# A change to a kernel

A Trainium2 kernel in raw Bass. Each change is traced through the code before it is run; then its result is given, and at the end why.

## The inputs

From the reference program:

~~~python
kernel_name = 'mk_hybrid_d1_jaxref_r8_621e21'
~~~

The reference program's inputs, by name, type and shape:

~~~text
L0_attn_a_q: float32 [4, 1024, 128]
L0_attn_a_w_qs: float32 [128, 1024]
L0_attn_a_w_ks: float32 [128, 1024]
L0_attn_a_w_vs: float32 [128, 1024]
L0_attn_a_w_rel_pos_k: float32 [192, 1024]
L0_attn_a_rel_embed_bias: float32 [1, 8, 1, 128]
L0_attn_a_rel_pos_bias: float32 [1, 8, 1, 128]
L0_attn_a_w_out: float32 [1024, 128]
L0_attn_a_b_out: float32 [128]
L0_attn_b_Wq: float32 [128, 128]
L0_attn_b_bq: float32 [128]
L0_attn_b_Wk: float32 [128, 8]
L0_attn_b_bk: float32 [8]
L0_attn_b_Wv: float32 [128, 8]
L0_attn_b_bv: float32 [8]
L0_attn_b_Wo: float32 [128, 128]
L0_attn_b_bo: float32 [128]
L0_ffn_Wg: float32 [8, 128]
L0_ffn_W1: float32 [8, 512, 128]
L0_ffn_b1: float32 [8, 512]
L0_ffn_Wo: float32 [128, 256]
L0_ffn_bo: float32 [128]
~~~

## The kernel

This version passes the check below. Parts that the changes do not touch are left out, as marked.

~~~python
import collections
import math
from contextlib import ExitStack
import numpy as np
import concourse.bass as bass
from concourse import mybir
from concourse.alu_op_type import AluOpType as ALU
F32 = mybir.dt.float32
F32R = mybir.dt.float32r
U32 = mybir.dt.uint32
I32 = mybir.dt.int32
ACT = mybir.ActivationFunctionType
AX = mybir.AxisListType.X
B, L, D = 4, 1024, 128
NT = B * L // 128
H, DK = 8, 128
NF = 96
E, FH = 8, 256
HB, DB = 16, 8
EPS_LN = 1e-5
EPS_TOPK = 1e-9
RW = 1152
NSP = 9
NP = 7
LATENCY = {"PE": 200, "ACT": 120, "DVE": 150, "POOL": 120, "DMA": 0}
SLACK = 4000.0
NEG = -1e30
NTI = H * NT
NQ = NTI // 4
NFT, NFL = 75, 64
NDUP = 128 - NFT
NFB = NFT + NFL - NDUP
NHC = B * H
LN_ORDER = [(0, 0), (0, 1), (1, 0), (0, 2), (1, 1), (0, 3), (1, 2), (1, 3), (2, 0), (2, 1), (3, 0), (2, 2), (3, 1), (2, 3),
            (3, 2), (3, 3)]
PARTS = ((0, 1), (2,), (3,)), ((0, 1), (2,))
PT = [[2 * L // 128 * len(p) + E - 1 for p in parts] for parts in PARTS]
PG = [[(t + 3) // 4 for t in row] for row in PT]
PP = [[(t + 1) // 2 for t in row] for row in PT]
MT = PT[0][0] + 1
ROWS = list(range(NT)), [n for k in range(8) for n in (3 * k, 3 * k + 1, 3 * k + 2, 24 + k)]
SC = float(DK) ** -0.5
SIGNALS = (
    "const b_masked w1_sub m_const "
    "d_rw d_rr d_w d_tab    d_late  d_bias d_wo  d_zero d_wb    d_out "
    "ln_t g_mm prod_mm u_mm ga_mm r_mm s_mm t_mm pv_mm out_mm xt_mm "
    "m_rmm m_tr m_mm m_ftr m_pmm m_dmm b_pmm b_vmm b_mmm b_nmt b_smm b_pvmm b_ot0 b_ot1 b_at b_omm "
    "ln_sd g_exp wg_hi ws_hi wc_hi tab_hi u_hi ga_hi xn_hi nat_hi "
    "r_act p_exp p_hi o_hi m_xhi m_sig m_wsum m_thi m_dsig w1_hi  b_whi  b_y b_yh b_keys b_exp b_os b_ahi "
    "dve_step ln_var ln_xn xn_lo nat_lo wg_lo w_mixed ws_lo wc_lo tab_lo x_bias "
    "u_lo ga_lo o_lo r_dve s_add p_lo r_inv x_add x_fin g_lg g_sub g_done "
    "m_hot m_rk m_map m_xd m_slot m_xlo m_gate m_dgate m_dsum m_sum m_tlo m_out w1_lo  b_wlo  b_init b_y2 b_vals b_max "
    "b_nm b_q2 b_ao0 b_ao1 b_alo b_out "
).split()
def splits(p):
    return lambda b, bank: [("ln_stats", p, b), ("ln_total", p, b), ("ln_scale", p, b, 0), ("ln_turn", p, b, 0, bank),
                            ("ln_scale", p, b, 1), ("ln_turn", p, b, 1, bank)]
def gates(g, b):
    return [(u, g, b) for u in ("gt_logits", "gt_best", "gt_place", "gt_share", "gt_combine")]
def ln_rank(p, b):
    return LN_ORDER.index((p, b))
def at(counts, f, part):
    return sum(counts[0]) * f + sum(counts[f][:part])
def part_of(f, n):
    return [n // 8 in p for p in PARTS[f]].index(True)
def rank(f, n):
    return NT * f + ROWS[f].index(n)
def place(f, b):
    part = part_of(f, 8 * b)
    return [("m_rank", f, b)] + ([("m_slot", f, part)] if b == PARTS[f][part][-1] else [])
def disp(f, part):
    return [("m_disp", f, n) for b in PARTS[f][part] for n in range(8 * b, 8 * b + 8)]
def plan_a():
    ln = splits(0)(0, 6)
    p = [("mix", 0), ("load", 1)] + ln[:3] + [("table", 0), ln[3], ("prod", 0, 7), ln[4], ("table", 1), ln[5]]
    p += [("u", 0, 0, 2), ("u", 0, 1, 3), ("copy", 0), ("g", 0, 4)]
    for t in range(3):
        p += [("r", t, 0), ("r", t, 1), ("r", t, 2), ("rout", t)]
        if t:
            p.append(("rin", t - 1))
# ... lines 81 to 148 left out
def last_norm(f):
    ln, gate = splits(2 * f + 1)(B - 1, 7), gates(f, B - 1)
    return [ln[:2], ln[2:3], ln[3:5], ln[5:], gate[:2], gate[2:4], gate[4:]]
def slot_pairs(f, first):
    groups = [(part, g) for part in range(len(PARTS[f])) for g in range(PG[f][part])]
    r, p = [], [("m_turn", f, 0, 0, 6), ("m_load", f, 0, 2)]
    for k, (part, g) in enumerate(groups):
        if k + 1 < len(groups):
            p.append(("m_turn", f, *groups[k + 1], 6))
            if k + 3 < len(groups):
                p.append(("m_load", f, *groups[k + 3]))
        for n in range(2 * g, min(2 * g + 2, PP[f][part])):
            j = len(r)
            r.append(p + [("m_mm", f, part, n, 2 * (j % 3 if j < first else j % 2)), ("m_store", f, part, n)])
            p = []
    return r
def back(f, k, fin, proj):
    r = [("m_sum", f, ROWS[f][k])] if k < NT and (f == 0 or ROWS[f][k] < 24) else []
    return r + [(u, f, ROWS[f][i], bank) for u, i, bank in (("m_fin", k - 1, fin), ("m_proj", k - 2, proj)) if 0 <= i < NT]
# ... lines 168 to 174 left out
    first, every = last[0] + 5, 1.1
    p, nb, early = [], 0, list(more[:6])
    for j, units in enumerate(slot_pairs(f, first)):
# ... lines 178 to 181 left out
        if nb > 10 and early:
            p.append(early.pop(0))
    p += [("m_gath", f, n) for n in range(8 * B - 8, 8 * B)]
    rest = [u for n in range(nb, NT + 2) for u in back(f, n, 3 + n % 2, 5)]
    rest.insert(len(rest) // 2, ("m_bias", f, B - 1))
    return p + spread(early + more[6:], rest + [("b_zero", 1)])
def plan_last():
    f, side = 1, dict(enumerate(last_norm(1) + [[("m_weigh",)]]))
    side.setdefault(10, []).append(("m_bias", 1, B - 1))
    side.setdefault(14, []).append(("m_bias", 1, 2))
    for part in range(2):
        side.setdefault(sum(PP[f][:part + 1]) - 1, []).extend(("m_gath", f, n) for b in PARTS[f][part] for n in range(8 * b, 8 * b + 8))
    first, p, k = PP[f][0] + 3, [], 0
    pairs = slot_pairs(f, first)
    def step(k, turn):
        r = [("m_dense", 24 + k // 4, k % 4, 2 * (turn % 2))] if k < NT else []
        return r + back(f, k, 7 - 3 * (k % 2), 5)
    turn = first
    for j, units in enumerate(pairs):
        if j >= first:
            units = [(*u[:4], 2 * (turn % 2)) if u[0] == "m_mm" else u for u in units]
            turn += 1
        p += units + side.pop(j, [])
        if j >= first:
            p += step(k, turn)
            k, turn = k + 1, turn + 1
    while k < NT + 2:
        p += step(k, turn)
        k, turn = k + 1, turn + 1
    return p
def spread(many, few, start=0):
    r, at = list(many[:start]), 0
    rest = many[start:]
    for i, m in enumerate(rest):
        r.append(m)
        upto = len(few) * (i + 1) // len(rest)
        r += few[at:upto]
        at = upto
    return r
def plan_b():
    def first(b):
        keys = [[("b_keys", b, half, q) for q in range(4)] for half in range(2)]
        return [("b_in", b, 4, 0), ("b_in", b, 4, 1), ("b_in2", b, 4, 0), ("b_in2", b, 4, 1)] + keys[0] + [
            ("b_in", b, 0, 0), ("b_in", b, 0, 1), ("b_in2", b, 0, 0), ("b_in2", b, 0, 1)] + keys[1] + [("b_vals", b)]
    def maxima(n):
        b, g = n // 4, n % 4
        return [("b_max", b, g, I, q, part) for I in range(7, -1, -1) for q in range(4) for part in range(1 + I // 4)]
    def heads(n):
        b, g = n // 4, n % 4
        return [(u, b, g, half) for u in ("b_in", "b_in2") for half in range(2)] if g else first(b) if b else []
    def shifts(n):
        return [("b_shift", n // 4, n % 4)] + [("b_shift2", n // 4, n % 4, half) for half in range(2)]
    def scores(n):
        b, g = n // 4, n % 4
        r, prev = [], []
        for ch in range(2):
            for J in range(4 * ch + 3, -1, -1):
                r += [("b_s", b, g, ch, J, q) for q in range(3)] + prev + [("b_s", b, g, ch, J, 3)]
                prev = [("b_pv", b, g, ch, J)] + ([("b_norm", b, g, ch)] if J == 0 else [])
        return r, prev
    def beside(b):
        r = (splits(3)(b - 1, 7) + gates(1, b - 1) + place(1, b - 1) if b else [])
        return r + (splits(2)(b + 1, 7) + [("xb_bias", b + 1)] if b + 1 < B else [("m_bias", 1, c) for c in PARTS[1][0]])
    lines, due = {}, {}
    def line(name, units, start, end):
        for i, u in enumerate(units):
            lines.setdefault(name, []).append(u)
            due[u] = start + (end - start) * (i + 0.5) / len(units)
# ... lines 250 to 345 left out
    def idle(u):
        f, here, lost = dict(free), {}, 0.0
        for i, (e, ns, need, make) in enumerate(steps(u)):
            ready = max([here.get(k, at_.get(k, 0.0)) for k in need] + [0.0])
            start = f["POOL"] if e == "DMA" else max(f[e], ready)
            if e == "PE" or i == 0 and e == "DVE":
                lost += start - f[e]
            f[e] = start + ns
            for k in make:
                here[k] = f[e] + LATENCY[e]
        return lost, f, here
# ... lines 357 to 381 left out
        _, f, here = idle(u)
# ... lines 383 to 391 left out
def mm3(e, out, lh, ll, rh, rl):
    e.matmul(out, lh, rh, start=True, stop=False)
    e.matmul(out, lh, rl, start=False, stop=False)
    return e.matmul(out, ll, rh, start=False, stop=True)
def over(ap, *pairs):
    return bass.AP(ap.tensor, ap.offset, [ap.ap[0], *[list(q) for q in pairs]])
class Program:
    def __init__(self, nc, dram):
        self.nc, self.dr = nc, dram
        self.ctx = ExitStack()
        with self.ctx as ctx:
            self.S = {n: ctx.enter_context(nc.semaphore(n)) for n in SIGNALS}
            self.d_x = [ctx.enter_context(nc.semaphore(f"d_x{b}")) for b in range(2)]
            self.d_rout = [ctx.enter_context(nc.semaphore(f"d_rout{i}")) for i in range(4)]
            self.d_rin = [ctx.enter_context(nc.semaphore(f"d_rin{i}")) for i in range(NSP)]
            self.d_copy = [ctx.enter_context(nc.semaphore(f"d_copy{i}")) for i in range(2)]
            self.d_spill = [ctx.enter_context(nc.semaphore(f"d_spill{i}")) for i in range(3)]
            self.d_fetch = [ctx.enter_context(nc.semaphore(f"d_fetch{i}")) for i in range(3)]
            self.d_w1 = [ctx.enter_context(nc.semaphore(f"d_w1_{k}")) for k in range(2)]
            self.memory()
            self.d_scat = [ctx.enter_context(nc.semaphore(f"d_scat{i}")) for i in range(2)]
            self.d_xs = [ctx.enter_context(nc.semaphore(f"d_xs{i}")) for i in range(2)]
            self.d_scat_last = ctx.enter_context(nc.semaphore("d_scat_last"))
            self.d_gs = [ctx.enter_context(nc.semaphore(f"d_gs{i}")) for i in range(4)]
            self.d_gath = [ctx.enter_context(nc.semaphore(f"d_gath{i}")) for i in range(NP)]
# ... lines 417 to 424 left out
    def memory(self):
        nc = self.nc
        keep = lambda n, s, d=F32: self.ctx.enter_context(nc.sbuf_tensor(n, s, d))
        self.ps = self.ctx.enter_context(nc.psum_tensor("ps", [128, 8, 512], F32))
# ... lines 429 to 444 left out
        with ExitStack() as c:
            st = lambda n, s, d=F32: c.enter_context(nc.sbuf_tensor("a_" + n, s, d))
# ... lines 447 to 449 left out
        with ExitStack() as c:
            self.w1st, self.w1r = (c.enter_context(nc.sbuf_tensor("a_" + n, [128, 2, 512], F32)) for n in ("w1st", "w1r"))
        self.share = []
        for skip in (3712, 2048):
            with ExitStack() as c:
                c.enter_context(nc.sbuf_tensor(f"a_skip{skip}", [128, skip], F32))
                self.share.append(c.enter_context(nc.sbuf_tensor(f"a_share{skip}", [128, 512], F32)))
        sb = lambda n, s, d=F32: self.ctx.enter_context(nc.sbuf_tensor("m_" + n, s, d))
# ... lines 458 to 462 left out
        self.tmp, self.rk = sb("tmp", [128, 320]), sb("rk", [128, B, 72])
# ... lines 464 to 468 left out
        self.xsd = [nc.dram_tensor(f"xsd{i}", (PT[0][i] * 128, 128), F32, kind="Internal").ap() for i in range(3)]
        self.gsd = [nc.dram_tensor(f"gsd{i}", (PT[0][i] * 128, FH), F32, kind="Internal").ap() for i in range(3)]
        with ExitStack() as c:
            sb = lambda n, s, d=F32: c.enter_context(nc.sbuf_tensor("a_" + n, s, d))
# ... lines 473 to 488 left out
            self.wsp = nc.dram_tensor("wsp", (H, 128, 1024), F32, kind="Internal").ap()
            self.rdr = nc.dram_tensor("rdr", (2, 512), F32, kind="Internal").ap()
            self.scr = nc.dram_tensor("scr", (4, 128, RW), F32, kind="Internal").ap()
# ... lines 492 to 494 left out
        sb = lambda n, s, d=F32: self.ctx.enter_context(nc.sbuf_tensor("r_" + n, s, d))
# ... lines 496 to 512 left out
        self.gg, self.sig, self.acc, self.th, self.tl = [], [], [], [], []
        self.gb = self.P[:, :, :].rearrange("p s (k n) -> p s k n", k=2)
        for f in range(2):
            with ExitStack() as c:
                buf = lambda n, s, d=F32: c.enter_context(nc.sbuf_tensor(f"m_{n}{f}", s, d))
                self.gg.append(buf("gg", [128, 4, 2, FH]))
                self.sig.append(buf("sig", [128, 3, 2, FH]))
                self.acc.append(buf("acc", [128, 2, FH]))
                self.th.append(buf("th", [128, 2, FH], F32R))
                self.tl.append(buf("tl", [128, 2, FH], F32R))
                if f == 0:
                    self.xn8 = buf("xn", [128, 8, 128])
                else:
                    self.dsig, self.dacc = buf("dsig", [128, 2, 2, FH]), buf("dacc", [128, 2, FH])
            self.K.append(sb(f"K{1 - f}", [128, 4, L], F32R))
            self.Q.append(sb(f"Q{1 - f}", [128, 4, L], F32R))
        self.K.reverse()
        self.Q.reverse()
    def bottom_row(self, e, out, name, sem, cs):
        v = self.dr[name][:, cs]
        e.dma_start(out[0:127, :], bass.AP(v.tensor, v.offset, [[0, 127], [1, cs.stop - cs.start]])).then_inc(sem, 16)
        e.dma_start(out[127:128, :], v[1:2, :]).then_inc(sem, 16)
    def sync(self, e):
        S, dr = self.S, self.dr
        xin = dr["q"].rearrange("(n p) d -> p n d", p=128)
        def weight_loads(h):
            hs = slice(128 * h, 128 * h + 128)
            for k, name in enumerate(("wq_t", "wk_t", "wv_t")):
                e.dma_start(self.wst[:, k, :], dr[name][hs, :]).then_inc(S["d_w"], 16)
            e.dma_start(self.gst[:, :, :], dr["wrel_t"][hs, :].rearrange("j (a f) -> j a f", a=2)).then_inc(S["d_w"], 16)
            e.dma_start(self.wx[:, 512:640], dr["w_out"][hs, :]).then_inc(S["d_w"], 16)
# ... lines 544 to 605 left out
        for plan in self.plans[1:]:
            for u in plan:
                if u[0] == "m_load":
                    self.load_rows(e, u)
                elif u[0] == "m_store":
# ... lines 611 to 613 left out
                    if f and part == 0 and n == 0:
                        e.wait_ge(S["m_sum"], NT)
                    rows = self.gsd[part][256 * n:256 * n + 128 * k, :].rearrange("(k p) d -> p k d", p=128)
                    e.dma_start(rows, self.gg[f][:, i % 4, 0:k, :]).then_inc(self.d_gs[i % 4], 16)
        xo = dr["out"].rearrange("(n p) d -> p n d", p=128)
        for b in range(B):
            e.wait_ge(S["m_out"], max(rank(1, n) for n in range(8 * b, 8 * b + 8)) + 1)
            e.dma_start(xo[:, 8 * b:8 * b + 8, :], self.x[:, 8 * b:8 * b + 8, :]).then_inc(S["d_out"], 16)
        e.wait_ge(S["d_out"], 16 * B)
    def load_rows(self, e, u):
        S = self.S
        _, f, part, g = u
# ... lines 626 to 636 left out
    def first_attention_done(self, e):
        S = self.S
        e.wait_ge(S["x_fin"], 2 * B)
        e.wait_ge(S["g_done"], B - 1)
        e.wait_ge(S["out_mm"], NQ)
        e.wait_ge(S["g_mm"], B - 1)
        e.wait_ge(S["g_exp"], B - 1)
        for t in range(NTI - 4, NTI):
            e.wait_ge(self.d_rout[t % 4], 16 * (t // 4 + 1))
    def gpsimd(self, e):
        S = self.S
# ... lines 648 to 686 left out
        for u in self.plans[1]:
# ... lines 688 to 706 left out
            elif u[0] == "b_zero":
                if u[1]:
                    e.wait_ge(S["m_ftr"], NT)
                    e.wait_ge(S["m_pmm"], NT)
                e.memset(self.K[u[1]][:, :, :].bitcast(F32), 0.0).then_inc(S["const"], 1)
            else:
# ... lines 713 to 715 left out
    def gpsimd_routed(self, e, u):
        S = self.S
        if u[0] == "m_disp":
# ... lines 719 to 732 left out
            for k in range(2):
                e.indirect_dma_start(self.xsd[part], bass.IndirectOffsetOnAxis(self.slot[:, k, n:n + 1], 0), rows,
                                     None).then_inc(sem, 16)
        elif u[0] == "m_gath":
            _, f, n = u
            i, part = NT * f + n, part_of(f, n)
            if n == 8 * PARTS[f][part][0]:
                end = at(PP, f, part + 1)
                for p in range(end - 4, end):
                    e.wait_ge(self.d_gs[p % 4], 16 * (p // 4 + 1))
            if i == 0:
                e.wait_ge(S["b_wlo"], 1)
            if i >= NP:
                e.wait_ge(S["m_sum"], rank(*divmod(i - NP, NT)) + 1 if n >= NP or f == 0 else NT)
            for k in range(2):
                e.indirect_dma_start(self.gb[:, i % NP, k, :], None, self.gsd[part],
                                     bass.IndirectOffsetOnAxis(self.slot[:, k, n:n + 1], 0)).then_inc(self.d_gath[i % NP], 16)
    def tensor(self, e):
        self.bank_free = {}
        self.expert = [e.alloc_register(f"expert{i}") for i in range(16)]
        self.tensor_attention_a(e)
        self.tensor_attention_b(e)
        for u in self.plans[2]:
            self.tensor_side(e, u)
    def tensor_side(self, e, u):
        S, ps, free = self.S, self.ps, self.bank_free
# ... lines 759 to 785 left out
    def rows_of(self, p, b, half):
        return self.xn8[:, 4 * half:4 * half + 4, :] if p == 1 and b == B - 1 else self.xn[:, :, :]
    def tensor_routed(self, e, u):
        S, ps, free = self.S, self.ps, self.bank_free
        if u[0] == "m_rank":
            _, f, b = u
            r = B * f + b + 1
            if r == 1:
                e.wait_ge(S["m_const"], 4)
            e.wait_ge(S["m_hot"], r)
            e.wait_ge(*free[7])
            e.matmul(ps[:, 7, 0:72], self.upper[:, :], self.both[:, :, :].rearrange("p n e -> p (n e)"), start=True, stop=False)
# ... lines 798 to 821 left out
                e.wait_ge(S["m_xlo"], at(PG, f, part) + n // 2 + 1)
            for t in range(2 * n, min(2 * n + 2, PT[f][part])):
                hb, cs = ps[:, bank + t % 2, :], slice(128 * (t % 4), 128 * (t % 4) + 128)
                e.wait_ge(*free[bank + t % 2])
                k = e.snap(self.expert[t % 16], min_val=0, max_val=E - 1)
                wh, wl = (w[:, bass.ds(k, 1), :].rearrange("p k n -> p (k n)") for w in (self.Wh, self.Wl))
                e.matmul(hb, self.sxh[:, s, cs], wh, start=True, stop=False)
                e.matmul(hb, self.sxh[:, s, cs], wl, start=False, stop=False)
                m = e.matmul(hb, self.sxl[:, s, cs], wh, start=False, stop=True)
                free[bank + t % 2] = S["m_gate"], i + 1
            m.then_inc(S["m_mm"], 1)
        elif u[0] == "m_dense":
            _, n, k, bank = u
            i, cs = 4 * (n - 24) + k, slice(L + 128 * (n - 24), L + 128 * (n - 24) + 128)
            if i == 0:
                e.wait_ge(S["xn_lo"], 2 * ln_rank(3, B - 1) + 2)
            for t in range(2):
                e.wait_ge(*free[bank + t])
                m = mm3(e, ps[:, bank + t, :], self.xh[:, cs], self.xl[:, cs], self.Wh[:, 2 * k + t, :], self.Wl[:, 2 * k + t, :])
                free[bank + t] = S["m_dgate"], i + 1
            m.then_inc(S["m_dmm"], 1)
        elif u[0] == "m_fin":
            _, f, n, bank = u
            i = rank(f, n)
            e.wait_ge(S["m_sum"], i + 1)
            e.wait_ge(*free[bank])
            acc = self.dacc[:, n % 2, :] if f and n >= 24 else self.acc[f][:, i % 2, :]
            for k in range(2):
                m = e.transpose(ps[:, bank, 128 * k:128 * k + 128], acc[:, 128 * k:128 * k + 128], self.ident[:, :])
            m.then_inc(S["m_ftr"], 1)
            free[bank] = S["m_tlo"], i + 1
        elif u[0] == "m_proj":
            _, f, n, bank = u
            i = rank(f, n)
            e.wait_ge(S["m_tlo"], i + 1)
            if i == 0:
                e.wait_ge(S["w1_lo"], E + 1)
            e.wait_ge(*free[bank])
            yb = ps[:, bank, 0:128]
# ... lines 861 to 867 left out
    def tensor_attention_a(self, e):
        S, ps, free = self.S, self.ps, self.bank_free
        xh, xl, ident = self.xh, self.xl, self.ident
        for u in self.plans[0]:
# ... lines 872 to 952 left out
            elif u[0] == "pv":
# ... lines 954 to 961 left out
                OB = ps[:, 6, :]
# ... lines 963 to 985 left out
    def tensor_attention_b(self, e):
        S, ps, free = self.S, self.ps, self.bank_free
# ... lines 988 to 990 left out
        for u in self.plans[1]:
            if u[0] == "b_in":
# ... lines 993 to 1000 left out
                nin += 1
                mm3(e, ps[:, 7, :], self.bwh[:, g, :], self.bwl[:, g, :], xh[:, cs], xl[:, cs]).then_inc(S["b_pmm"], 1)
                free[7] = S["b_y"], nin
            elif u[0] == "b_vals":
# ... lines 1005 to 1091 left out
    def scalar(self, e):
        self.scalar_attention_a(e)
        self.scalar_attention_b(e)
        for u in self.plans[2]:
            self.scalar_side(e, u)
    def scalar_side(self, e, u):
        S, ps = self.S, self.ps
# ... lines 1099 to 1101 left out
        elif u[0] == "ln_turn":
# ... lines 1103 to 1107 left out
            elif p == 2 and half == 0:
                e.wait_ge(S["g_mm"], b + 3)
            e.activation(self.xh[:, cs], ps[:, bank, :], ACT.Copy).then_inc(S["xn_hi"], 1)
            if p == 0:
                if b >= 2:
                    e.wait_ge(S["pv_mm"], 128 * (b - 1))
                e.activation(self.nath[:, b % 2, 4 * half:4 * half + 4, :], self.xn[:, :, :], ACT.Copy).then_inc(S["nat_hi"], 1)
        elif u[0] == "gt_place":
            _, g, b = u
# ... lines 1117 to 1119 left out
        elif u[0] == "m_turn":
# ... lines 1121 to 1123 left out
            if i >= 2:
                e.wait_ge(S["m_mm"], self.pairs_until(i - 2))
            e.activation(self.sxh[:, i % 2, 0:w], ps[:, bank, 0:w], ACT.Copy).then_inc(S["m_xhi"], 1)
        elif u[0] == "m_mm":
            _, f, part, n, bank = u
            i, k = at(PP, f, part) + n, min(2, PT[f][part] - 2 * n)
            if i == 0:
                self.first_attention_done(e)
            e.wait_ge(S["m_mm"], i + 1)
            if i >= 3:
                e.wait_ge(S["m_gate"], i - 2)
            e.activation(self.sig[f][:, i % 3, 0:k, :], ps[:, bank:bank + k, FH:512], ACT.Tanh, scale=0.5).then_inc(S["m_sig"], 1)
        elif u[0] == "m_dense":
            _, n, k, bank = u
            i = 4 * (n - 24) + k
            e.wait_ge(S["m_dmm"], i + 1)
            if i >= 2:
                if i % 4 == 1:
                    e.wait_ge(S["m_sum"], rank(1, n - 1) + 1)
                else:
                    e.wait_ge(S["m_dsum"], 3 * ((i - 2) // 4) + (i - 2) % 4 + 1)
            e.activation(self.dsig[:, i % 2, :, :], ps[:, bank:bank + 2, FH:512], ACT.Tanh, scale=0.5).then_inc(S["m_dsig"], 1)
        elif u[0] == "m_sum":
            _, f, n = u
            i = rank(f, n)
            k = NT * f + n
            e.wait_ge(self.d_gath[k % NP], 32 * (k // NP + 1))
            if i >= 2:
                e.wait_ge(S["m_ftr"], i - 1)
            e.activation(self.acc[f][:, i % 2, :], self.gb[:, k % NP, 0, :], ACT.Copy,
                         scale=self.pw[:, n, 0:1]).then_inc(S["m_wsum"], 1)
        elif u[0] == "m_fin":
            _, f, n, bank = u
            i = rank(f, n)
            e.wait_ge(S["m_ftr"], i + 1)
            if i >= 2:
                e.wait_ge(S["m_pmm"], i - 1)
            e.activation(self.th[f][:, i % 2, :], ps[:, bank, 0:FH], ACT.Copy).then_inc(S["m_thi"], 1)
    def pairs_until(self, group):
        f, g = divmod(group, sum(PG[0]))
        part = [g < sum(PG[f][:p + 1]) for p in range(3)].index(True)
        return at(PP, f, part) + min(2 * (g - sum(PG[f][:part])) + 2, PP[f][part])
    def scalar_weights(self, e, h):
        S = self.S
        if h:
            e.wait_ge(S["prod_mm"], h)
        e.wait_ge(S["w_mixed"], h + 1)
        e.activation(self.wsh[:, :], self.wx[:, :], ACT.Copy).then_inc(S["ws_hi"], 1)
    def scalar_attention_a(self, e):
        S, ps = self.S, self.ps
# ... lines 1174 to 1178 left out
        for u in self.plans[0]:
# ... lines 1180 to 1184 left out
            elif u[0] == "route":
                e.wait_ge(S["wg_lo"], 1)
                e.activation(self.wgh[:, :], self.wgs[:, :], ACT.Copy).then_inc(S["wg_hi"], 1)
            elif u[0] == "w1":
                k = u[1]
                if k < E:
                    e.wait_ge(S["w1_sub"], k + 1)
                    e.activation(self.Wh[:, k, :], self.w1st[:, k % 2, :], ACT.Copy).then_inc(S["w1_hi"], 1)
                else:
                    e.wait_ge(S["d_wo"], 16)
                    e.activation(self.oh[:, :, :].rearrange("p k d -> p (k d)"), self.w1st[:, k % 2, 0:256],
                                 ACT.Copy).then_inc(S["w1_hi"], 1)
            elif u[0] == "table":
                k, n = u[1], (128, NFB)[u[1]]
                e.wait_ge(S["d_tab"], 48)
                e.activation(self.cut[k], self.raw[k], ACT.Copy, scale=self.tmask[0:n, 2 * k:2 * k + 1]).then_inc(S["tab_hi"], 1)
            elif u[0] == "mix":
                self.scalar_weights(e, u[1])
            elif u[0] == "prod":
                _, h, bank = u
                e.wait_ge(S["prod_mm"], h + 1)
                if h >= 3:
                    e.wait_ge(self.d_spill[h % 3], 16 * (h // 3))
                e.activation(self.wc[:, h % 3, 0, :], ps[:, bank, :], ACT.Copy).then_inc(S["wc_hi"], 1)
            elif u[0] == "u":
                _, qd, side, bank = u
                e.wait_ge(S["u_mm"], 2 * qd + side + 1)
                e.activation(self.ua[:, qd % 2, side, :], ps[:, bank, :], ACT.Copy).then_inc(S["u_hi"], 1)
            elif u[0] == "g":
                _, qd, bank = u
                e.wait_ge(S["ga_mm"], qd + 1)
                e.activation(self.gah[:, qd % 2, :], ps[:, bank, :], ACT.Copy).then_inc(S["ga_hi"], 1)
            elif u[0] == "r" and u[2] != 1:
                _, t, k = u
# ... lines 1219 to 1221 left out
                e.activation(self.rt[:, t % 2, 384 * k:384 * k + 384], ps[:, (3 * t + k) % 2, 0:384],
                             ACT.Copy).then_inc(S["r_act"], 1)
            elif u[0] == "exp":
                t = u[1]
# ... lines 1226 to 1231 left out
            elif u[0] == "t":
                n = 8 * u[1] + u[2]
                e.wait_ge(S["t_mm"], n + 1)
                if n >= 2:
                    e.wait_ge(S["pv_mm"], n - 1)
                e.activation(self.Ph[:, n % 2, :], ps[:, 4 + n % 2, :], ACT.Copy).then_inc(S["p_hi"], 1)
            elif u[0] == "pv" and u[2] == 7:
                qd = u[1]
                e.wait_ge(S["pv_mm"], 8 * qd + 8)
                if qd:
                    e.wait_ge(S["out_mm"], qd)
                e.activation(self.osh[:, :], ps[:, 6, :], ACT.Copy).then_inc(S["o_hi"], 1)
    def scalar_attention_b(self, e):
        S, ps = self.S, self.ps
        nin = nst = 0
        for u in self.plans[1]:
            if u[0] == "b_prepare":
                e.wait_ge(S["d_wb"], 64)
                e.activation(self.bwh[:, :, :], self.pst, ACT.Copy).then_inc(S["b_whi"], 1)
                e.wait_ge(S["d_wb"], 64)
                e.activation(self.bvh[:, :], self.wvst[:, :], ACT.Copy).then_inc(S["b_whi"], 1)
            elif u[0] == "b_in":
                g, k = u[2], nin % 2
# ... lines 1255 to 1257 left out
                e.activation(self.y[:, k, :], ps[:, 7, :], ACT.Identity, bias=self.bq[:, g:g + 1],
                             scale=DB ** -0.5 if g < 4 else 1.0).then_inc(S["b_y"], 1)
                nin += 1
                e.wait_ge(S["b_y"], nin)
                e.activation(self.yh[:, k, :], self.y[:, k, :], ACT.Copy).then_inc(S["b_yh"], 1)
            elif u[0] == "b_keys":
                _, b, half, q = u
# ... lines 1265 to 1271 left out
                e.activation(self.K[b % 2][32 * q:32 * q + 32, q, os], self.yk[32 * q:32 * q + 32, half, :],
                             ACT.Copy).then_inc(S["b_keys"], 1)
            elif u[0] == "b_s":
                _, b, g, ch, J, q = u
# ... lines 1276 to 1278 left out
                if nst > NP and (nst - 1 - NP) % 4 == 0:
                    e.wait_ge(S["b_pvmm"], (nst - 1 - NP) // 4 + 1)
                elif nst == 1:
                    e.wait_ge(S["b_wlo"], 1)
                    e.wait_ge(S["m_sum"], NT)
                e.activation(self.P[:, pt, off:512], ps[:, bank, off:512], ACT.Exp).then_inc(S["b_exp"], 1)
            elif u[0] == "b_norm":
                _, b, g, ch = u
                e.wait_ge(S["b_pvmm"], 12 * (4 * b + g) + (4 if ch == 0 else 12))
                if 4 * b + g:
                    e.wait_ge(S[("b_ot0", "b_ot1")[ch]], 4 * b + g)
                e.activation(self.os_[:, ch, :], ps[:, 6, :], ACT.Copy).then_inc(S["b_os"], 1)
            elif u[0] == "b_out":
                _, b, half = u
                e.wait_ge(S["b_at"], 2 * b + half + 1)
                e.activation(self.ah[:, half, :], ps[:, 7, :], ACT.Copy).then_inc(S["b_ahi"], 1)
            else:
                self.scalar_side(e, u)
    def vector(self, e):
        self.steps = 0
        self.vector_attention_a(e)
        self.vector_attention_b(e)
        for u in self.plans[2]:
            self.vector_side(e, u)
    def step(self, i):
        i.then_inc(self.S["dve_step"], 1)
        self.steps += 1
    def vector_side(self, e, u):
        S, ps, x = self.S, self.ps, self.x
        if u[0] == "ln_stats":
            _, p, b = u
            if p == 0:
                e.wait_ge(self.d_x[min(b, 1)], 48 if b else 16)
            elif p == 1:
                e.wait_ge(S["x_fin"], 2 * b + 2)
# ... lines 1314 to 1320 left out
        elif u[0] == "ln_total":
# ... lines 1322 to 1326 left out
            e.wait_ge(S["dve_step"], self.steps)
            e.tensor_scalar(self.ve[:, :], mv[:, :, 1], EPS_LN, None, ALU.add).then_inc(S["ln_var"], 1)
        elif u[0] == "ln_scale":
            _, p, b, half = u
# ... lines 1331 to 1349 left out
        elif u[0] == "ln_turn":
            _, p, b, half, bank = u
            cs = slice(L * (b % 2) + 512 * half, L * (b % 2) + 512 * half + 512)
            e.wait_ge(S["xn_hi"], 2 * ln_rank(p, b) + half + 1)
            e.tensor_tensor(self.xl[:, cs], ps[:, bank, :], self.xh[:, cs].bitcast(F32), ALU.subtract).then_inc(S["xn_lo"], 1)
            if p == 0:
                ks = slice(4 * half, 4 * half + 4)
# ... lines 1357 to 1395 left out
        elif u[0] == "gt_combine":
# ... lines 1397 to 1406 left out
            if g:
                e.wait_ge(S["m_sum"], NT)
            for k in range(2):
                i = e.tensor_tensor(self.hot[:, k, ns, :], over(self.iota[:, :], (0, 8), (1, E)),
                                    over(self.if8[:, :, k], (2, 8), (0, E)), ALU.is_equal)
            self.step(i)
            e.tensor_scalar(self.pw[:, ns, :], self.pv2[:, :, :], 0.5, None, ALU.mult)
            e.tensor_tensor(self.csum[:, ns], self.pv2[:, :, 0], self.pv2[:, :, 1], ALU.add).then_inc(S["g_done"], 1)
            e.wait_ge(S["dve_step"], self.steps)
            e.tensor_tensor(self.both[:, 0:8, :], self.hot[:, 0, ns, :], self.hot[:, 1, ns, :], ALU.add).then_inc(S["m_hot"], 1)
        else:
            self.vector_routed(e, u)
    def vector_routed(self, e, u):
        S, ps, x = self.S, self.ps, self.x
        if u[0] == "m_rank":
            _, f, b = u
            e.wait_ge(S["m_rmm"], B * f + b + 1)
            e.tensor_copy(self.rk[:, b, :], ps[:, 7, 0:72]).then_inc(S["m_rk"], 1)
        elif u[0] == "m_slot":
            _, f, part = u
# ... lines 1427 to 1458 left out
            if f:
                e.wait_ge(S["m_mm"], at(PP, f, 0))
                e.wait_ge(S["m_sum"], NT * f)
            e.tensor_scalar(self.mapi[:, part, :], self.mapf[:, :], float(E - 1), None, ALU.min).then_inc(S["m_map"], 1)
            for k in range(2):
                for b in bs:
# ... lines 1465 to 1472 left out
        elif u[0] == "m_disp":
# ... lines 1474 to 1479 left out
            e.tensor_scalar(self.xd[:, i % 2, 0:127], x[:, n, 0:127], self.mv[:, 1 + b, n % 8, 0:1], self.rs[:, 1 + b, n % 8:n % 8 + 1],
                            ALU.subtract, ALU.mult).then_inc(S["m_xd"], 1)
        elif u[0] == "m_bias":
            _, f, b = u
# ... lines 1484 to 1498 left out
        elif u[0] == "m_mm":
# ... lines 1500 to 1502 left out
            if i >= 4:
                e.wait_ge(self.d_gs[i % 4], 16 * (i // 4))
            e.scalar_tensor_tensor(self.gg[f][:, i % 4, 0:k, :], self.sig[f][:, i % 3, 0:k, :], 1.0, ps[:, bank:bank + k, 0:FH],
                                   ALU.add, ALU.mult).then_inc(S["m_gate"], 1)
        elif u[0] == "m_weigh":
            ns, parts = slice(8 * B - 8, 8 * B), [self.tmp[:, 64 * k:64 * k + 64].rearrange("p (n e) -> p n e", e=E) for k in range(2)]
            e.wait_ge(S["dve_step"], self.steps)
            e.wait_ge(S["g_done"], 2 * B)
            for k in range(2):
                i = e.tensor_tensor(parts[k], self.hot[:, k, ns, :], over(self.pw[:, 8 * B - 8, k:k + 1], (2, 8), (0, E)), ALU.mult)
            self.step(i)
            e.wait_ge(S["dve_step"], self.steps)
            self.step(e.tensor_tensor(self.rk[:, B - 1, 0:64].rearrange("p (n e) -> p n e", e=E), parts[0], parts[1], ALU.add))
        elif u[0] == "m_dense":
            _, n, k, bank = u
            i = 4 * (n - 24) + k
            g, acc = self.dsig[:, i % 2, :, :], self.dacc[:, n % 2, :]
            e.wait_ge(S["m_dsig"], i + 1)
            e.scalar_tensor_tensor(g, g, 1.0, ps[:, bank:bank + 2, 0:FH], ALU.add, ALU.mult).then_inc(S["m_dgate"], 1)
            e.wait_ge(S["m_dgate"], i + 1)
            if k:
                e.wait_ge(S["m_dsum"], 3 * (n - 24) + k)
            else:
                e.wait_ge(S["dve_step"], self.steps)
                if n >= 26:
                    e.wait_ge(S["m_ftr"], rank(1, n - 2) + 1)
            for t in range(2):
                w = self.rk[:, B - 1, 8 * (n - 24) + 2 * k + t:8 * (n - 24) + 2 * k + t + 1]
                if k + t == 0:
                    m = e.tensor_scalar(acc, g[:, t, :], w, None, ALU.mult)
                else:
                    m = e.scalar_tensor_tensor(acc, g[:, t, :], w, acc, ALU.mult, ALU.add)
                if t == 0:
                    self.step(m)
                    e.wait_ge(S["dve_step"], self.steps)
            m.then_inc(S["m_sum" if k == 3 else "m_dsum"], 1)
        elif u[0] == "m_sum":
            _, f, n = u
            i = rank(f, n)
            e.wait_ge(S["m_wsum"], NT * f + n + 1)
            acc = self.acc[f][:, i % 2, :]
            e.scalar_tensor_tensor(acc, self.gb[:, (NT * f + n) % NP, 1, :], self.pw[:, n, 1:2], acc, ALU.mult, ALU.add).then_inc(S["m_sum"], 1)
        elif u[0] == "m_fin":
            _, f, n, bank = u
            i = rank(f, n)
            e.wait_ge(S["m_thi"], i + 1)
            e.tensor_tensor(self.tl[f][:, i % 2, :], ps[:, bank, 0:FH], self.th[f][:, i % 2, :].bitcast(F32),
                            ALU.subtract).then_inc(S["m_tlo"], 1)
        elif u[0] == "m_proj":
            _, f, n, bank = u
            e.wait_ge(S["dve_step"], self.steps)
            e.wait_ge(S["m_pmm"], rank(f, n) + 1)
            e.tensor_tensor(x[:, n, :], ps[:, bank, 0:128], x[:, n, :], ALU.add).then_inc(S["m_out"], 1)
    def vector_weights(self, e, h):
        S = self.S
# ... lines 1558 to 1582 left out
    def vector_attention_a(self, e):
        S, ps, x = self.S, self.ps, self.x
        for u in self.plans[0]:
            if u[0][0:3] in ("ln_", "gt_") or u[0][0:2] == "m_":
                self.vector_side(e, u)
            elif u[0] == "x_bias":
# ... lines 1589 to 1591 left out
                xs = x[:, 8 * b:8 * b + 8, :]
                e.tensor_tensor(xs, xs, over(self.bo[:, :], (0, 8), (1, 128)), ALU.add).then_inc(S["x_bias"], 1)
            elif u[0] == "route":
                e.wait_ge(S["d_late"], 80)
# ... lines 1596 to 1609 left out
            elif u[0] == "table":
                k, n = u[1], (128, NFB)[u[1]]
                e.wait_ge(S["tab_hi"], k + 1)
                e.scalar_tensor_tensor((self.fa, self.fb)[k][:, :], self.raw[k], self.tmask[0:n, 2 * k + 1:2 * k + 2],
                                       self.cut[k].bitcast(F32), ALU.mult, ALU.add).then_inc(S["tab_lo"], 1)
            elif u[0] == "mix":
                self.vector_weights(e, u[1])
# ... lines 1617 to 1643 left out
            elif u[0] == "s":
# ... lines 1645 to 1650 left out
                e.tensor_tensor_reduce(
                    out=w, in0=ps[:, 2:4, :].rearrange("p a n -> p (a n)"), in1=w, scale=-1.0, scalar=3e38,
                    op0=ALU.add, op1=ALU.min, accum_out=self.nm[:, t % 8:t % 8 + 1]).then_inc(S["s_add"], 1)
            elif u[0] == "tlow":
                n = 8 * u[1] + u[2]
# ... lines 1656 to 1665 left out
            elif u[0] == "out":
# ... lines 1667 to 1674 left out
                if first:
                    e.tensor_tensor(to.rearrange("p (k n) -> p k n", k=4), got, share, ALU.mult).then_inc(S["x_add"], 1)
                else:
                    self.step(e.tensor_tensor(got, got, share, ALU.mult))
                    e.wait_ge(S["dve_step"], self.steps)
                    e.wait_ge(S["x_add"], qd - 1)
                    e.tensor_tensor(to, ps[:, bank, :], to, ALU.add).then_inc(S["x_add"], 1)
            elif u[0] == "xt":
                _, b, half, bank = u
# ... lines 1684 to 1686 left out
                e.tensor_tensor(x[:, n0:n0 + 4, :], ps[:, bank, :].rearrange("p (k d) -> p k d", k=4), x[:, n0:n0 + 4, :],
                                ALU.add).then_inc(S["x_fin"], 1)
    def vector_attention_b(self, e):
        S, ps, x = self.S, self.ps, self.x
        nin = nmax = 0
        self.first_attention_done(e)
        for u in self.plans[1]:
            if u[0] == "b_prepare":
# ... lines 1695 to 1698 left out
                e.wait_ge(S["d_wb"], 64)
                e.tensor_scalar(self.bq[:, 0:4], self.bq[:, 0:4], DB ** -0.5, None, ALU.mult).then_inc(S["b_init"], 1)
                e.memset(self.NM[:, :, :, :], 0.0).then_inc(S["b_init"], 1)
                e.memset(self.V[:, :, :, :], 1.0).then_inc(S["b_init"], 1)
                e.memset(self.mx[:, :, :, :, :], NEG * 10).then_inc(S["b_init"], 1)
            elif u[0] == "xb_bias":
# ... lines 1705 to 1708 left out
                e.wait_ge(S["ln_xn"], 2 * ln_rank(2, b) + 2)
                e.tensor_tensor(xs, xs, over(self.bvo[:, 8:136], (0, 8), (1, 128)), ALU.add).then_inc(S["x_bias"], 1)
            elif u[0] == "b_in2":
                _, b, g, half = u
# ... lines 1713 to 1798 left out
def log_gamma(x):
    f = np.float32
    co = [676.520368121885098567009190444019, -1259.13921672240287047156078755283, 771.3234287776530788486528258894,
          -176.61502916214059906584551354, 12.507343278686904814458936853, -0.13857109526572011689554707,
          9.984369578019570859563e-6, 1.50563273514931155834e-7]
    z = (x - f(1)).astype(f)
    s = np.full_like(x, f(0.99999999999980993227684700473478))
    for i, c in enumerate(co):
        s = (s + f(c) / (z + f(i + 1))).astype(f)
    t = (f(7.5) + z).astype(f)
    lt = (f(math.log(7.5)) + np.log1p((z / f(7.5)).astype(f))).astype(f)
    return (((z + f(.5) - t / lt) * lt).astype(f) + (f(math.log(math.sqrt(2 * math.pi))) + np.log(s)).astype(f)).astype(f)
# ... lines 1811 to 1825 left out
def kernel(**inputs):
# ... lines 1827 to 1837 left out
    def rows(w):
        a = np.zeros(w.shape[:-1] + (32,), w.dtype)
        for k in range(3):
            a[..., 8 * k:8 * k + 8] = w
        return a
# ... lines 1843 to 1869 left out
    dram = {k: nc.dram_tensor(f"in_{k}", v.shape, mybir.dt.from_np(v.dtype), kind="ExternalInput").ap()
            for k, v in arrays.items()}
    dram["out"] = nc.dram_tensor("out_0", (B * L, D), F32, kind="ExternalOutput").ap()
# ... lines 1873 to 1876 left out
~~~

## The check

Each version is built for the chip and then run in the instruction-level simulator with its race detector on. The run must end, and the outputs must be finite and agree with the reference within bounds. A version can fail by a data race, a semaphore race, a deadlock, NaN or inf, wrong values, a read of memory that it has not written, or a refusal by the build. The simulator fills memory that was never written with NaN and refuses most reads of bytes that still belong to an earlier tile. The race detector takes semaphore waits and drains, with what follows from them, as order. Queue order serves between TensorE's matmuls and transposes, except in the row-tile case below; on another engine it does not order a compute instruction's write after an earlier compute instruction's read, whatever the distance. It also counts as data races, when nothing orders them, two engines on one PSUM bank and 32-partition quadrant, reads included; two matmuls from different row tiles of one tiling mode into one bank and quadrant; and two Pool instructions in which different Q7 cores both read or both write the same 16 partitions, the cores being counted from each operand's start partition. A wait on an engine's compute instruction covers its earlier compute instructions. Most reads of SBUF or PSUM bytes last written under another tensor's name are refused, padding included.

## Change 1, to the kernel above

~~~diff
--- before.py
+++ after.py
@@ -38,7 +38,8 @@
 PG = [[(t + 3) // 4 for t in row] for row in PT]
 PP = [[(t + 1) // 2 for t in row] for row in PT]
 MT = PT[0][0] + 1
-ROWS = list(range(NT)), [n for k in range(8) for n in (3 * k, 3 * k + 1, 3 * k + 2, 24 + k)]
+ROWS_LAST = [24, 25] + [n for k in range(6) for n in (*range(4 * k, 4 * k + 4), 26 + k)]
+ROWS = list(range(NT)), ROWS_LAST
 SC = float(DK) ** -0.5
 SIGNALS = (
     "const b_masked w1_sub m_const "
@@ -52,6 +53,8 @@
     "m_hot m_rk m_map m_xd m_slot m_xlo m_gate m_dgate m_dsum m_sum m_tlo m_out w1_lo  b_wlo  b_init b_y2 b_vals b_max "
     "b_nm b_q2 b_ao0 b_ao1 b_alo b_out "
 ).split()
+def scaled(i):
+    return min(2 * i + 3, 64)
 def splits(p):
     return lambda b, bank: [("ln_stats", p, b), ("ln_total", p, b), ("ln_scale", p, b, 0), ("ln_turn", p, b, 0, bank),
                             ("ln_scale", p, b, 1), ("ln_turn", p, b, 1, bank)]
@@ -65,6 +68,8 @@
     return [n // 8 in p for p in PARTS[f]].index(True)
 def rank(f, n):
     return NT * f + ROWS[f].index(n)
+def sum_rank(f, n):
+    return NT * f + [m for m in ROWS[f] if f == 0 or m < 24].index(n)
 def place(f, b):
     part = part_of(f, 8 * b)
     return [("m_rank", f, b)] + ([("m_slot", f, part)] if b == PARTS[f][part][-1] else [])
@@ -191,23 +196,28 @@
     side.setdefault(14, []).append(("m_bias", 1, 2))
     for part in range(2):
         side.setdefault(sum(PP[f][:part + 1]) - 1, []).extend(("m_gath", f, n) for b in PARTS[f][part] for n in range(8 * b, 8 * b + 8))
-    first, p, k = PP[f][0] + 3, [], 0
-    pairs = slot_pairs(f, first)
-    def step(k, turn):
-        r = [("m_dense", 24 + k // 4, k % 4, 2 * (turn % 2))] if k < NT else []
-        return r + back(f, k, 7 - 3 * (k % 2), 5)
-    turn = first
-    for j, units in enumerate(pairs):
-        if j >= first:
+    begin, first, p, k = PP[f][0], PP[f][0] + 6, [], 0
+    todo = list(range(33))
+    def dense(turn):
+        return [("m_dense", todo.pop(0), 2 * (turn % 2))] if todo else []
+    turn = begin
+    for j, units in enumerate(slot_pairs(f, begin)):
+        if j >= begin:
             units = [(*u[:4], 2 * (turn % 2)) if u[0] == "m_mm" else u for u in units]
             turn += 1
         p += units + side.pop(j, [])
+        if j >= begin:
+            p += dense(turn)
+            turn += 1
         if j >= first:
-            p += step(k, turn)
-            k, turn = k + 1, turn + 1
+            p += back(f, k, 7 - 3 * (k % 2), 5)
+            k += 1
     while k < NT + 2:
-        p += step(k, turn)
-        k, turn = k + 1, turn + 1
+        if k >= NT or ROWS[f][k] < 24:
+            p += dense(turn)
+            turn += 1
+        p += back(f, k, 7 - 3 * (k % 2), 5)
+        k += 1
     return p
 def spread(many, few, start=0):
     r, at = list(many[:start]), 0
@@ -523,7 +533,7 @@
                 if f == 0:
                     self.xn8 = buf("xn", [128, 8, 128])
                 else:
-                    self.dsig, self.dacc = buf("dsig", [128, 2, 2, FH]), buf("dacc", [128, 2, FH])
+                    self.dsig, self.dacc = buf("dsig", [128, 4, 2, FH]), buf("dacc", [128, 2, 2, FH])
             self.K.append(sb(f"K{1 - f}", [128, 4, L], F32R))
             self.Q.append(sb(f"Q{1 - f}", [128, 4, L], F32R))
         self.K.reverse()
@@ -743,7 +753,7 @@
             if i == 0:
                 e.wait_ge(S["b_wlo"], 1)
             if i >= NP:
-                e.wait_ge(S["m_sum"], rank(*divmod(i - NP, NT)) + 1 if n >= NP or f == 0 else NT)
+                e.wait_ge(S["m_sum"], sum_rank(*divmod(i - NP, NT)) + 1 if n >= NP or f == 0 else NT)
             for k in range(2):
                 e.indirect_dma_start(self.gb[:, i % NP, k, :], None, self.gsd[part],
                                      bass.IndirectOffsetOnAxis(self.slot[:, k, n:n + 1], 0)).then_inc(self.d_gath[i % NP], 16)
@@ -831,8 +841,10 @@
                 free[bank + t % 2] = S["m_gate"], i + 1
             m.then_inc(S["m_mm"], 1)
         elif u[0] == "m_dense":
-            _, n, k, bank = u
-            i, cs = 4 * (n - 24) + k, slice(L + 128 * (n - 24), L + 128 * (n - 24) + 128)
+            _, i, bank = u
+            if i == 4 * 8:
+                return
+            k, cs = i % 4, slice(L + 128 * (i // 4), L + 128 * (i // 4) + 128)
             if i == 0:
                 e.wait_ge(S["xn_lo"], 2 * ln_rank(3, B - 1) + 2)
             for t in range(2):
@@ -843,9 +855,9 @@
         elif u[0] == "m_fin":
             _, f, n, bank = u
             i = rank(f, n)
-            e.wait_ge(S["m_sum"], i + 1)
+            e.wait_ge(*((S["m_dsum"], 4 * (n - 24) + 4) if f and n >= 24 else (S["m_sum"], sum_rank(f, n) + 1)))
             e.wait_ge(*free[bank])
-            acc = self.dacc[:, n % 2, :] if f and n >= 24 else self.acc[f][:, i % 2, :]
+            acc = self.dacc[:, n % 2, 0, :] if f and n >= 24 else self.acc[f][:, i % 2, :]
             for k in range(2):
                 m = e.transpose(ps[:, bank, 128 * k:128 * k + 128], acc[:, 128 * k:128 * k + 128], self.ident[:, :])
             m.then_inc(S["m_ftr"], 1)
@@ -1134,15 +1146,23 @@
                 e.wait_ge(S["m_gate"], i - 2)
             e.activation(self.sig[f][:, i % 3, 0:k, :], ps[:, bank:bank + k, FH:512], ACT.Tanh, scale=0.5).then_inc(S["m_sig"], 1)
         elif u[0] == "m_dense":
-            _, n, k, bank = u
-            i = 4 * (n - 24) + k
-            e.wait_ge(S["m_dmm"], i + 1)
-            if i >= 2:
-                if i % 4 == 1:
-                    e.wait_ge(S["m_sum"], rank(1, n - 1) + 1)
-                else:
-                    e.wait_ge(S["m_dsum"], 3 * ((i - 2) // 4) + (i - 2) % 4 + 1)
-            e.activation(self.dsig[:, i % 2, :, :], ps[:, bank:bank + 2, FH:512], ACT.Tanh, scale=0.5).then_inc(S["m_dsig"], 1)
+            _, i, bank = u
+            if i < 32:
+                e.wait_ge(S["m_dmm"], i + 1)
+                if i >= 4:
+                    e.wait_ge(*((S["m_dsum"], 4 * (i // 4 - 1) + i % 4) if i % 4 else (S["m_dsig"], scaled(i - 4))))
+                e.activation(self.dsig[:, i % 4, :, :], ps[:, bank:bank + 2, FH:512], ACT.Tanh, scale=0.5).then_inc(S["m_dsig"], 1)
+            if i:
+                d, k = divmod(i - 1, 4)
+                e.wait_ge(S["m_dgate"], i)
+                e.wait_ge(S["m_hot"], 2 * B + 1)
+                if k == 0 and d >= 2:
+                    e.wait_ge(S["m_ftr"], rank(1, 24 + d - 2) + 1)
+                for t in range(2):
+                    c = 8 * d + 2 * k + t
+                    m = e.activation((self.dsig[:, (i - 1) % 4, t, :] if k else self.dacc[:, d % 2, t, :]),
+                                     self.dsig[:, (i - 1) % 4, t, :], ACT.Copy, scale=self.rk[:, B - 1, c:c + 1])
+                m.then_inc(S["m_dsig"], 1)
         elif u[0] == "m_sum":
             _, f, n = u
             i = rank(f, n)
@@ -1512,30 +1532,24 @@
                 i = e.tensor_tensor(parts[k], self.hot[:, k, ns, :], over(self.pw[:, 8 * B - 8, k:k + 1], (2, 8), (0, E)), ALU.mult)
             self.step(i)
             e.wait_ge(S["dve_step"], self.steps)
-            self.step(e.tensor_tensor(self.rk[:, B - 1, 0:64].rearrange("p (n e) -> p n e", e=E), parts[0], parts[1], ALU.add))
+            e.tensor_tensor(self.rk[:, B - 1, 0:64].rearrange("p (n e) -> p n e", e=E), parts[0], parts[1],
+                            ALU.add).then_inc(S["m_hot"], 1)
         elif u[0] == "m_dense":
-            _, n, k, bank = u
-            i = 4 * (n - 24) + k
-            g, acc = self.dsig[:, i % 2, :, :], self.dacc[:, n % 2, :]
-            e.wait_ge(S["m_dsig"], i + 1)
-            e.scalar_tensor_tensor(g, g, 1.0, ps[:, bank:bank + 2, 0:FH], ALU.add, ALU.mult).then_inc(S["m_dgate"], 1)
-            e.wait_ge(S["m_dgate"], i + 1)
-            if k:
-                e.wait_ge(S["m_dsum"], 3 * (n - 24) + k)
-            else:
-                e.wait_ge(S["dve_step"], self.steps)
-                if n >= 26:
-                    e.wait_ge(S["m_ftr"], rank(1, n - 2) + 1)
-            for t in range(2):
-                w = self.rk[:, B - 1, 8 * (n - 24) + 2 * k + t:8 * (n - 24) + 2 * k + t + 1]
-                if k + t == 0:
-                    m = e.tensor_scalar(acc, g[:, t, :], w, None, ALU.mult)
-                else:
-                    m = e.scalar_tensor_tensor(acc, g[:, t, :], w, acc, ALU.mult, ALU.add)
-                if t == 0:
-                    self.step(m)
-                    e.wait_ge(S["dve_step"], self.steps)
-            m.then_inc(S["m_sum" if k == 3 else "m_dsum"], 1)
+            _, i, bank = u
+            if i < 32:
+                g = self.dsig[:, i % 4, :, :]
+                e.wait_ge(S["m_dsig"], max(1, 2 * i))
+                e.scalar_tensor_tensor(g, g, 1.0, ps[:, bank:bank + 2, 0:FH], ALU.add, ALU.mult).then_inc(S["m_dgate"], 1)
+            d, k = divmod(i - 1, 4)
+            if k and i:
+                acc = self.dacc[:, d % 2, :, :]
+                e.wait_ge(S["m_dsig"], scaled(i - 1))
+                if k > 1:
+                    e.wait_ge(S["m_dsum"], 4 * d + k - 1)
+                e.tensor_tensor(acc, acc, self.dsig[:, (i - 1) % 4, :, :], ALU.add).then_inc(S["m_dsum"], 1)
+                if k == 3:
+                    e.wait_ge(S["m_dsum"], 4 * d + 3)
+                    e.tensor_tensor(acc[:, 0, :], acc[:, 0, :], acc[:, 1, :], ALU.add).then_inc(S["m_dsum"], 1)
         elif u[0] == "m_sum":
             _, f, n = u
             i = rank(f, n)
~~~

### Trace

1. The diff, hunk by hunk.
- `ROWS_LAST`: row order of f=1.
- `scaled(i)`: a threshold on `m_dsig`.
- `sum_rank`: a count on `m_sum`.
- `plan_last`: the dense units become `("m_dense", i, bank)` with i = 0..32. They start at pair `PP[1][0]`, and `back` starts 6 pairs later.
- Memory: `dsig` becomes [128,4,2,256] and `dacc` [128,2,2,256].
- Gather: its `m_sum` wait uses `sum_rank`.
- PE: dense indices change, and `m_fin` waits on `m_dsum` or `m_sum` and reads `dacc[:, n % 2, 0, :]`.
- ACT: Tanh i, then two scaled Copies for i-1.
- DVE: `m_weigh` increments `m_hot`. Dense is a gate plus `tensor_tensor` adds on `m_dsum`. `m_sum` loses the eight dense increments.

2. Plan arithmetic. `PT[1]` = 39, 23 and `PP[1]` = 20, 12, so there are 32 pairs, with begin=20 and first=26. Pairs 20..31 emit dense 0..11 and `back` k=0..5. In the while loop, k=6 is row 26 and emits no dense. Of k=6..31, the six values 6, 11, 16, 21, 26, 31 skip, leaving 20 trips for dense 12..31. k=32 emits dense 32, and k=33 finds `todo` empty. `ROWS_LAST` has 2 + 6·5 = 32 distinct rows: 24, 25, 0..3, 26, 4..7, 27 and so on to 20..23, 31. All units are emitted.

3. Does any `m_fin` precede its row's last sum in the plan? Row 24+d finishes in unit 4d+4.
- Row 24: fin at k=1 (pair 27), unit 4 at pair 24.
- Row 25: fin at k=2 (pair 28), unit 8 also at pair 28, but `dense` is appended before `back`.
- Row 26: fin at k=7, unit 12 at k=7, before it.
- Row 27: units 13, 14, 15 at k=8, 9, 10, none at 11, unit 16 at k=12, fin at k=12.
- Row 28: unit 20 and fin at k=17.
- Row 31: unit 32 and fin at k=32.

Every engine follows this order, so PE never waits on work placed behind its own fin. No cycle arises here.

4. `m_dsig` counts. Unit 0 gives Tanh 0 → 1. Unit i gives Tanh i → 2i and scale i-1 → 2i+1. Unit 31 gives 62 and 63; unit 32 gives 64. The gate waits for `max(1, 2 * i)`, which is exactly Tanh i. Scale i is 2i+3, and scale 31 is 64, matching the `min`. Both Copies precede the one increment on the same engine, so it covers them.

5. `m_dsum` counts. The adds for k=1, 2, 3 give 4d+1, 4d+2, 4d+3, and the fold gives 4d+4. Each add waits for the preceding one, and the fold waits for 4d+3. PE waits for `4 * (n - 24) + 4`. At i=0, `divmod(-1, 4)` gives k=3, but `if k and i` stops it. At i=32, d=7 and k=3: add and fold run, the gate is skipped by `i < 32`, and PE returns.

6. Can Tanh i overwrite `dsig[i%4]` while unit i-4 still uses it? For i=5 the wait is `m_dsum` ≥ 1, the add for index 1. For i=30 it is 4·6+2=26, the add for index 26. For i=4 there is no DVE add; ACT itself read the slot in scale 0, and the wait is `scaled(0)` = 3. For i=28 it is `scaled(24)` = 51. All reads are covered by completion, not by queue order.

7. `dacc` reuse. ACT writes slot d%2 at unit 4d+1. For d=2 (unit 9, pair 29) it waits for `m_ftr` ≥ 33, the transpose of row 24, done at pair 27. For d=4 (unit 17, k=13) it needs row 26, whose fin is at k=7. That transpose waited for the fold, so DVE's read of half 1 is also ordered. For k=1 the DVE add waits for a scale later than the k=0 Copies, so both halves were written under this name before being read.

8. The scale Copies read `dsig` after `m_dgate` ≥ i, and `rk` after `m_hot` ≥ 9. `gt_combine` increments `m_hot` once per (g, b), 8 in all. `gates(1,3)` sits at side 4..6 and `m_weigh` at side 7, making 9 on the same engine. `m_rank` waits for at most 7. The Copy with a [128,1] scale is the ACTIVATE scale operand, which the Trainium skill's ScalarE page allows as a per-partition pointer.

9. Removed waits. The old dense code waited on `dve_step` for `rk`; DVE no longer reads `rk` there. The last `m_weigh` add left `dve_step`: can a later DVE write to `tmp` race with its read? Only units whose body is left out could write it, the `m_bias` units at pairs 10 and 14 and the `m_turn` units, so no use of `tmp` is shown.

10. `m_sum` now counts 32 for f=0 and 24 for f=1. `sum_rank(1, n)` is 32+n. Gather i=39 (n=7) waits for 33, the sum of row 0; n=23 waits for 49, row 16. With n<7 it waits for NT. The fin of row 0 waits for 33. The ACT `m_wsum` count, 32+n+1, is unaffected because sums still run n=0..23. Unseen lines may hold other `m_sum` waits; none of the printed ones exceeds 56.

11. `acc` slots use i%2 of the full rank. Row 3 (rank 37, slot 1) and row 4 (rank 39, slot 1) are consecutive sums. Row 4's Copy waits for `m_ftr` ≥ 38, which is rank 37 transposed, at k=6, before k=7. Row 0 waits for 33, met at k=1. The sync wait on `m_out` uses `rank`, and `m_out` is still incremented for all 32 rows in that order.

12. Space. The f=1 buffers are gg 8192, sig 6144, acc, th and tl 2048 each, dsig 8192 and dacc 4096 bytes, in total 32768. K0 and Q0, allocated over them, are 16384 each, also 32768. It fits exactly and reaches no neighbour. The bytes newly used lie in Q0. Their first writes follow `m_dmm`, after all PE attention work, and `m_dgate`, after DVE's earlier writes.

13. PSUM. From pair 20 the mm units take banks 0-1 and dense 2-3; later dense units alternate. fin takes 7 or 4, proj 5, turn 6. Every matmul waits on `free[bank]`; dense records `m_dgate` i+1, and that gate followed Tanh i through `m_dsig`. ACT and DVE therefore never share a bank unordered. The scale Copies touch SBUF only.

14. The counts, slots, space and plan order all close. The riskiest new access is ACT writing `dacc[:, d % 2, t, :]` over a row that PE may still be transposing; `e.wait_ge(S["m_ftr"], rank(1, 24 + d - 2) + 1)` closes it. What remains is the left-out `m_bias` and `m_turn` bodies and unseen `m_sum` waits. The forecast is a pass.

Verdict before the run: it passes the check (chance of passing: 87 in 100).

### Result

The version passed the check.

## Why change 1 passed

A near version failed with a data race:

~~~text
RaceCondition: Single-core race (core 0)
READ(m_acc1) without proper synchronization with prior op WRITE(m_acc1) which is DVE instruction #4602, but this READ is only synchronized with DVE instructions through #4601.
Prior Instruction I-37671 : DVE TensorScalarPtr wait:S[m_wsum]>=39 out=[dt.float32@m_acc1_set:[[512, 128], [1, 256]]] in=[dt.float32@r_P_set+1792:[[3584, 128], [1, 256]], dt.float32@m_pw_set+13:[[64, 128], [1, 1]], dt.float32@m_acc1_set:[[512, 128], [1, 256]]] op0=AluOpType.mult reverse0=False op1=AluOpType.add reverse1=False apply_transpose=False is_tensor_scalar_addr=False is_scalar_tensor_tensor=True is_tensor_tensor_scan=False negate_second_output=False  update:S[m_sum]++1
[cut]
~~~

From that version to this one (the hunks that bear on the fault; 2 others are left out):

~~~diff
--- before.py
+++ after.py
@@ -39,5 +39,5 @@
 PP = [[(t + 1) // 2 for t in row] for row in PT]
 MT = PT[0][0] + 1
-ROWS_LAST = [24, 25, 26, 0, 1, 2, 27, 3, 4, 5, 6, 28, 7, 8, 9, 10, 29, 11, 12, 13, 14, 30, 15, 16, 17, 18, 31, 19, 20, 21, 22, 23]
+ROWS_LAST = [24, 25] + [n for k in range(6) for n in (*range(4 * k, 4 * k + 4), 26 + k)]
 ROWS = list(range(NT)), ROWS_LAST
 SC = float(DK) ** -0.5
@@ -69,4 +69,6 @@
 def rank(f, n):
     return NT * f + ROWS[f].index(n)
+def sum_rank(f, n):
+    return NT * f + [m for m in ROWS[f] if f == 0 or m < 24].index(n)
 def place(f, b):
     part = part_of(f, 8 * b)
@@ -195,9 +197,9 @@
     for part in range(2):
         side.setdefault(sum(PP[f][:part + 1]) - 1, []).extend(("m_gath", f, n) for b in PARTS[f][part] for n in range(8 * b, 8 * b + 8))
-    begin, first, p = 13, PP[f][0] + 6, []
-    todo = [i for i in range(33)]
+    begin, first, p, k = PP[f][0], PP[f][0] + 6, [], 0
+    todo = list(range(33))
     def dense(turn):
         return [("m_dense", todo.pop(0), 2 * (turn % 2))] if todo else []
-    turn, k = begin, 0
+    turn = begin
     for j, units in enumerate(slot_pairs(f, begin)):
         if j >= begin:
@@ -208,9 +210,9 @@
             p += dense(turn)
             turn += 1
-        if j >= first or ROWS[f][k] >= 24 and 4 * (ROWS[f][k] - 24) + 4 < 33 - len(todo):
+        if j >= first:
             p += back(f, k, 7 - 3 * (k % 2), 5)
             k += 1
     while k < NT + 2:
-        if todo and (k >= NT or k % 4 or 4 * (ROWS[f][k] - 24) + 4 >= 33 - len(todo)):
+        if k >= NT or ROWS[f][k] < 24:
             p += dense(turn)
             turn += 1
@@ -854,5 +856,5 @@
             _, f, n, bank = u
             i = rank(f, n)
-            e.wait_ge(S["m_sum"], i + 1)
+            e.wait_ge(*((S["m_dsum"], 4 * (n - 24) + 4) if f and n >= 24 else (S["m_sum"], sum_rank(f, n) + 1)))
             e.wait_ge(*free[bank])
             acc = self.dacc[:, n % 2, 0, :] if f and n >= 24 else self.acc[f][:, i % 2, :]
@@ -1544,9 +1546,9 @@
                 e.wait_ge(S["m_dsig"], scaled(i - 1))
                 if k > 1:
-                    e.wait_ge(S["m_dsum"], 3 * d + k - 1)
+                    e.wait_ge(S["m_dsum"], 4 * d + k - 1)
                 e.tensor_tensor(acc, acc, self.dsig[:, (i - 1) % 4, :, :], ALU.add).then_inc(S["m_dsum"], 1)
                 if k == 3:
-                    e.wait_ge(S["m_dsum"], 3 * d + 3)
-                    e.tensor_tensor(acc[:, 0, :], acc[:, 0, :], acc[:, 1, :], ALU.add).then_inc(S["m_sum"], 1)
+                    e.wait_ge(S["m_dsum"], 4 * d + 3)
+                    e.tensor_tensor(acc[:, 0, :], acc[:, 0, :], acc[:, 1, :], ALU.add).then_inc(S["m_dsum"], 1)
         elif u[0] == "m_sum":
             _, f, n = u
~~~

The easiest place to break is the wait that releases the transpose in `m_fin`. Dense folds and routed sums finish in DVE program order, while a count taken from `rank` is right only if that order equals `ROWS_LAST`.

The near version put both on `m_sum` and waited for `i + 1`. Its DVE write waits for `m_wsum` 39 = 32+6+1 and reads `pw` at +13, so it is the sum of row 6. Row 6 has rank 42 there, so its `m_fin` waited for 43. By the near plan, unit 20 is emitted at k=10 just before that sum. Before it stand 32 sums of f=0, four folds and rows 0 to 5, which make 42, so row 28's fold makes 43. The wait is met one instruction early, as "only synchronized with DVE instructions through #4601" says. The message does not print the reader; it is likely the row 6 transpose.

Here folds increment `m_dsum`, and `m_fin` waits for `4 * (n - 24) + 4`, or for `sum_rank(f, n) + 1` on `m_sum`. `m_sum` now has only routed sums as producers and `m_dsum` only dense adds and folds, each in its own order. The new `ROWS_LAST`, the later `begin` and the skip at dense rows together also keep folds in rank order; either protection alone is not run. The rule, from the message and code: a counted wait covers an engine's instructions only through the one whose increment meets it.

On a chip. No chip run of this version is shown, and a pass in the simulator leaves that open.

The trace in hindsight. The forecast was right. Steps 3, 5 and 10 decide it: fold positions, `m_dsum` counts and `sum_rank` values recount correctly. The trace never asked whether a fold could satisfy a routed row's wait, and step 14 ranked the `dacc` overwrite as riskiest instead.

Step 5 is false in "Each add waits for the preceding one": `if k > 1` gives that wait to k=2 and k=3 only. The k=1 add needs just the scale count, since the previous fold works on the other `dacc` slot.

Steps 9 and 10 left open the unseen `m_bias` and `m_turn` bodies and unseen `m_sum` waits; the pass settles these for the simulator.

To carry over. When one semaphore counts two kinds of producers and their interleaving is rescheduled, list the increments in program order and check that the value awaited is the intended producer's own; separate counters remove that dependence.
